# A change to a kernel

A Trainium2 kernel in Tile. Each change is traced through the code before it is run; then its result is given, and at the end why.

## The inputs

The reference program's inputs, by name, type and shape:

~~~text
L0_attn_a_x: float32 [4, 1024, 256]
L0_attn_a_W_dq: float32 [128, 256]
L0_attn_a_W_uq: float32 [256, 128]
L0_attn_a_W_dkv: float32 [128, 256]
L0_attn_a_W_uk: float32 [256, 128]
L0_attn_a_W_uv: float32 [256, 128]
L0_attn_a_W_o: float32 [256, 256]
L0_attn_b_conv_w: float32 [256, 4]
L0_attn_b_Wq: float32 [256, 128]
L0_attn_b_Wk: float32 [256, 128]
L0_attn_b_Wv: float32 [256, 256]
L0_attn_b_Wb: float32 [256, 4]
L0_attn_b_Wg: float32 [256, 256]
L0_attn_b_norm_w: float32 [64]
L0_attn_b_Wo: float32 [256, 256]
L0_ffn_wf: float32 [256, 256]
L0_ffn_uf: float32 [256, 256]
L0_ffn_bf: float32 [256]
L0_ffn_wi: float32 [256, 256]
L0_ffn_ui: float32 [256, 256]
L0_ffn_bi: float32 [256]
L0_ffn_wc: float32 [256, 256]
L0_ffn_uc: float32 [256, 256]
L0_ffn_bc: float32 [256]
L0_ffn_wo: float32 [256, 256]
L0_ffn_uo: float32 [256, 256]
L0_ffn_bo: float32 [256]
L0_ffn_in_c: float32 [256]
~~~

## The kernel

This version passes the check below. Parts that the changes do not touch are left out, as marked.

~~~python
import math
from contextlib import ExitStack
import concourse.bass as bass
import concourse.tile as tile
from concourse import mybir
from concourse.bass import ds
from concourse.masks import make_identity
from concourse._compat import with_exitstack
F32 = mybir.dt.float32
BF16 = mybir.dt.bfloat16
AF = mybir.ActivationFunctionType
ALU = mybir.AluOpType
AX = mybir.AxisListType
PSUM = bass.MemoryType.PSUM
P = 128
B, T, C = 4, 1024, 256
KC = C // P
TT = 32
NTL = T // TT
EPS = 1e-5
NEG = -1e30
NH, HS = 16, 16
QL = KVL = 128
H, DK, DV = 4, 32, 64
class Ctx:
    pass
def attention(k, w, x):
    nc, tc = k.nc, k.tc
    NT = T // P
    NG = NH // 4
    NU = B * NG
    ROW = HS
    STEPS = [
# ... lines 34 to 37 left out
    with ExitStack() as es:
        wp = es.enter_context(tc.tile_pool(name="a_w", bufs=1))
        big = es.enter_context(tc.tile_pool(name="a_big", bufs=1))
        sm = es.enter_context(tc.tile_pool(name="a_sm", bufs=2))
        dr = es.enter_context(tc.tile_pool(name="a_dram", bufs=2, space=bass.MemoryType.DRAM))
        pys = es.enter_context(tc.tile_pool(name="a_psy", bufs=1, space=PSUM))
        pss = es.enter_context(tc.tile_pool(name="a_pss", bufs=7, space=PSUM))
# ... lines 45 to 48 left out
        def load(b):
            bt = batches[b]
            bt.xn = {}
            bt.xa = big.tile([P, NT, C], F32, tag="xa", name="xa", bufs=3)
            n = 2 if b == 0 else 4
            for q in range(NT // n):
                nc.sync.dma_start(
                    out=bt.xa[:, ds(n * q, n), :],
                    in_=x[b, ds(q * n * P, n * P), :].rearrange("(n p) d -> p n d", p=P),
                )
        load(0)
        wdqT = wp.tile([P, KC, QL], F32, name="wdqT")
        wdkvT = wp.tile([P, KC, KVL], F32, name="wdkvT")
        nc.scalar.dma_start(out=wdkvT, in_=w["W_dkvT"].rearrange("(k p) m -> p k m", p=P))
        nc.scalar.dma_start(out=wdqT, in_=w["W_dqT"].rearrange("(k p) m -> p k m", p=P))
        wq = wp.tile([P, C], F32, name="wq")
        wk = wp.tile([P, C], F32, name="wk")
        ve = wp.tile([P, C], F32, name="ve")
        mask = wp.tile([P, 512], F32, name="mask")
        nc.gpsimd.memset(mask, 0.0)
        nc.gpsimd.affine_select(
            out=mask[:, 384:], in_=mask[:, 384:], compare_op=ALU.is_ge, fill=NEG, base=0,
            pattern=[[-1, P]], channel_multiplier=1,
        )
        identb = wp.tile([P, P], BF16, name="identb")
        nc.scalar.copy(identb, k.ident)
        mb = wp.tile([P, P], BF16, name="mb")
        nc.gpsimd.memset(mb, 0.0)
        nc.gpsimd.affine_select(
            out=mb, in_=mb, compare_op=ALU.is_ge, fill=NEG, base=0,
            pattern=[[1, P]], channel_multiplier=-1,
        )
        kbuf = [wp.tile([P, T], F32, name=f"k{i}") for i in range(3)]
        qbuf = [wp.tile([P, T], F32, name=f"q{i}") for i in range(3)]
        for i, t in enumerate(kbuf + qbuf):
            (nc.vector if i % 2 else nc.gpsimd).memset(t, 0.0)
        vb = [wp.tile([P, NT, NH, 32], F32, name=f"vb{i}") for i in range(2)]
        def clear_values():
            for t in vb:
                nc.gpsimd.memset(t, 0.0)
                nc.gpsimd.memset(t[:, :, :, ROW : ROW + 1], 1.0)
        prep = sm.tile([P, 4, 512], F32, tag="p", name="prep", bufs=3).rearrange("p j t -> p (j t)")
# ... lines 91 to 96 left out
        neg = sm.tile([P, 4, 512], F32, tag="p", name="neg", bufs=3).rearrange("p j t -> p (j t)")
# ... lines 98 to 104 left out
        for t in kbuf:
            nc.sync.dma_start(out=t[ds(ROW, 4, step=32), :], in_=neg)
        ps = pss.tile([P, KC, P], F32, tag="s", name="ps_wq")
        for kc in range(KC):
            nc.tensor.transpose(ps[:, kc, :], wuq[:, kc, :], k.ident)
        nc.scalar.activation(wq, ps.rearrange("p k m -> p (k m)"), AF.Copy, scale=1.0 / math.sqrt(HS))
        ps = pss.tile([P, KVL], F32, tag="s", name="ps_p1")
        for kc in range(KC):
            nc.tensor.matmul(ps, wuq[:, kc, :], wuk[:, kc, :], start=kc == 0, stop=kc == KC - 1)
        nc.scalar.copy(p1, ps)
        ps = pss.tile([P, C], F32, tag="s", name="ps_ke")
        nc.tensor.matmul(ps, p1, wdq, start=True, stop=True)
        nc.scalar.copy(wk, ps)
        ps = pss.tile([P, C], F32, tag="s", name="ps_ve")
# ... lines 119 to 121 left out
        def stats(b, c):
            bt = batches[b]
            st = sm.tile([P, 2, 6], F32, tag="stats", name="stats")
            mv = sm.tile([P, 2, 2], F32, tag="mv", name="mv")
            rs = sm.tile([P, 2], F32, tag="rs", name="rs")
# ... lines 127 to 132 left out
            for i in range(2):
                xn = sm.tile([P, C], F32, tag="xn", name="xn", bufs=4)
# ... lines 135 to 138 left out
        def first_norm(n):
            bt = batches[0]
            mv = sm.tile([P, 4, 2], F32, tag="mv4", name="mv4")
            rs = sm.tile([P, 4], F32, tag="rs4", name="rs4")
            for i in range(4):
                st = sm.tile([P, 2, 6], F32, tag="stats", name="stats")
# ... lines 145 to 148 left out
            for i in range(4):
                xn = sm.tile([P, C], F32, tag="xn", name="xn", bufs=4)
# ... lines 151 to 154 left out
        def turn(b, c, after=False):
            bt = batches[b]
            if c == 0 and not after:
                bt.xnT = big.tile([P, KC, NT, P], F32, tag="xnT", name="xnT")
            ps = pss.tile([P, KC, 2, P], F32, tag="s", name="ps_ln")
# ... lines 160 to 168 left out
        def latent(b, n, name, wt):
            bt = batches[b]
            if n == 0:
                setattr(bt, name, big.tile([P, T], F32, tag=name, name=name))
            ps = pss.tile([P, 512], F32, tag="s", name="ps_lat")
            for kc in range(KC):
                nc.tensor.matmul(
                    ps, wt[:, kc, :], bt.xnT[:, kc, ds(4 * n, 4), :].rearrange("p n t -> p (n t)"),
                    start=kc == 0, stop=kc == KC - 1,
                )
            nc.scalar.copy(getattr(bt, name)[:, ds(n * 512, 512)], ps)
        def vals(b, j):
            bt = batches[b]
            ps = pss.tile([P, 2, C], F32, tag="s", name="ps_v")
            for i in range(2):
                nc.tensor.matmul(ps[:, i, :], bt.ckv[:, ds((j + i) * P, P)], ve, start=True, stop=True)
            nc.scalar.copy(
                vb[b % 2][:, ds(j, 2), :, 0:HS], ps.rearrange("p n (h d) -> p n h d", d=HS)
            )
        def feature(b, mc, n, name, wt, src):
            bt = batches[b]
            if mc == n == 0:
                setattr(bt, name, big.tile([P, KC, T], F32, tag=name, name=name))
            ps = pss.tile([P, 512], F32, tag="s", name="ps_f")
            nc.tensor.matmul(
                ps, wt[:, ds(mc * P, P)], getattr(bt, src)[:, ds(n * 512, 512)], start=True, stop=True
            )
            nc.scalar.copy(getattr(bt, name)[:, mc, ds(n * 512, 512)], ps)
        def heads(i, n=None):
# ... lines 198 to 203 left out
            for j in range(4):
                for dst, src, by in ((u.k, bt.kall, nc.sync), (u.q, bt.qall, nc.scalar)):
# ... lines 206 to 208 left out
                    )
        def normed(b, after=False):
            out = [lambda c=c: stats(b, c) for c in range(0, NT, 2)]
            for i, c in enumerate(range(0, NT, 2)):
                out.insert(min(2 * i + 2, len(out)), lambda c=c: turn(b, c, after))
            return out
# ... lines 215 to 227 left out
        def first_cells(g):
            f = k.f
            ps = pss.tile([P, KC], F32, tag="s", name="ps_z0")
# ... lines 231 to 236 left out
            if g == "c":
                nc.vector.scalar_tensor_tensor(f["zc"], ps, 2.0, f["bc"], ALU.mult, ALU.add)
            else:
                nc.vector.tensor_tensor(f["z" + g], ps, f["b" + g], ALU.add)
        def rows(j):
            return ds(32 * j, 32)
        def quad(i, s):
            first = units[i + 1] if i + 1 < NU else None
            second = units[i] if i >= 0 else None
            qt, c0, n, half, kt = STEPS[s]
            if second is not None:
                p = sm.tile([P, 4, 512], F32, tag="p", name="p", bufs=3)
                second.p[s] = p
                q0 = 512 - n
            if first is not None and s == 0:
                first.m = sm.tile([P, 2, 4, 4], F32, tag="m", name="m")
                first.m0 = sm.tile([P, 4, 4], F32, tag="m0", name="m0")
            kinds = []
            if first is None or second is None:
                kinds.append([(first is not None, j) for j in range(4)])
            else:
                kinds += [[(False, 2), (True, 0), (False, 3), (True, 1)]]
                kinds += [[(False, 0), (True, 2), (False, 1), (True, 3)]]
            def make(kind):
                tiles = []
                diag = kt >= 4 * half
                for one, j in kind:
                    ps = pss.tile([P, 512], F32, tag="s", name="ps_s1" if one else "ps_s2")
                    tiles.append(ps)
                    if diag and not one:
                        nc.tensor.matmul(ps[:, :P], identb, mb, start=True, stop=True)
                for (one, j), ps in zip(kind, tiles):
                    if one:
                        nc.tensor.matmul(
                            ps[:, :n], first.q[rows(j), ds(qt * P, P)], first.k[rows(j), ds(c0, n)],
                            start=True, stop=True,
                        )
                    else:
                        nc.tensor.matmul(
                            ps[:, :n], second.k[rows(j), ds(kt * P, P)],
                            second.q[rows(j), ds(half * 512 + q0, n)], start=not diag, stop=True,
                            skip_group_check=diag,
                        )
                for (one, j), ps in zip(kind, tiles):
                    if not one:
                        nc.scalar.activation(p[:, j, q0:], ps[:, :n], AF.Exp)
                        continue
                    if c0 + n == (qt + 1) * P:
                        junk = sm.tile([P, 512], BF16, tag="junk", name="junk")
                        nc.vector.tensor_tensor_reduce(
                            out=junk[:, :n], in0=ps[:, :n], in1=mask[:, 512 - n :], scale=1.0,
                            scalar=-3e38 if qt < 4 else first.m0[:, j, qt - 4 : qt - 3],
                            op0=ALU.add, op1=ALU.max, accum_out=first.m[:, qt // 4, j, qt % 4 : qt % 4 + 1],
                        )
                    else:
                        nc.vector.tensor_reduce(
                            first.m0[:, j, qt - 4 : qt - 3], ps[:, :n], AX.X, ALU.max
                        )
            make(kinds[0])
            yield
            for kind in kinds[1:]:
                make(kind)
            yield
        def greatest(i, half):
            u = units[i]
            ps = pss.tile([16, P], F32, tag="s", name="ps_m")
            nc.tensor.transpose(ps, u.m[:, half].rearrange("p j q -> p (j q)"), k.ident)
            mT = sm.tile([16, P], F32, tag="mT", name="mT")
            nc.scalar.copy(mT, ps)
            d = dr.tile([16, P], F32, tag="md", name="md")
            nc.sync.dma_start(out=d, in_=mT)
            nc.sync.dma_start(
                out=u.q[ds(ROW, 4, step=32), ds(half * 512, 512)],
                in_=d.rearrange("(j q) t -> j (q t)", j=4),
            )
        def values(i, s):
            u = units[i]
            _, _, n, half, kt = STEPS[s]
            q0 = 512 - n
            last = kt == 4 * half + 3
            if kt == 0:
                u.y = pys.tile([P, 512], F32, tag="y", name="ps_y")
            for j in range(4):
                nc.tensor.matmul(
                    u.y[ds(32 * j, 32), q0:], vb[u.b % 2][:, kt, 4 * u.g + j, :], u.p[s][:, j, q0:],
                    start=kt == 0, stop=last,
                )
            if last:
                u.ys = sm.tile([P, 512], F32, tag="ys", name="ys")
                nc.scalar.copy(u.ys, u.y)
        def weighed(i, half):
            u = units[i]
            xa = batches[u.b].xa
            pt = pss.tile([P, 4, 4, 32], F32, tag="s", name="ps_yT")
# ... lines 331 to 334 left out
            rec = sm.tile([P, 4, 4], F32, tag="rec", name="rec")
            nc.vector.reciprocal(rec, pt[:, :, :, ROW])
            yt = sm.tile([P, 4, 4, HS], F32, tag="yt", name="yt")
# ... lines 338 to 347 left out
        LAG = 2
        with tc.manual_schedule():
            def first_half(n):
                return [
                    lambda: turn(0, 4 * n), lambda: turn(0, 4 * n + 2),
                    lambda: latent(0, n, "ckv", wdkvT), lambda: latent(0, n, "qd", wdqT),
                    lambda: feature(0, 0, n, "kall", wk, "ckv"),
                    lambda: feature(0, 0, n, "qall", wq, "qd"),
                    lambda: heads(0, n),
                ]
# ... lines 358 to 374 left out
            LONG = (1, 3, 4, 5, 6, 7, 8, 9)
# ... lines 376 to 422 left out
def feed_and_delta(k, w, out):
    nc, tc, f = k.nc, k.tc, k.f
    GT = 8
    SUB = 7
    LAG = GT + SUB + 3
    W = TT + 1
    with ExitStack() as es:
        wp = es.enter_context(tc.tile_pool(name="d_w", bufs=1))
        hp = es.enter_context(tc.tile_pool(name="d_h", bufs=3))
        big = es.enter_context(tc.tile_pool(name="d_big", bufs=1))
        sm = es.enter_context(tc.tile_pool(name="d_sm", bufs=1))
        kp = es.enter_context(tc.tile_pool(name="d_keep", bufs=LAG))
        io = es.enter_context(tc.tile_pool(name="d_io", bufs=2))
        gp = es.enter_context(tc.tile_pool(name="d_g", bufs=6))
        cp = es.enter_context(tc.tile_pool(name="d_cell", bufs=4))
        dr = es.enter_context(tc.tile_pool(name="d_dram", bufs=2, space=bass.MemoryType.DRAM))
        pps = es.enter_context(tc.tile_pool(name="d_ps", bufs=3, space=PSUM))
        pzu = es.enter_context(tc.tile_pool(name="d_psz", bufs=1, space=PSUM))
        pq = es.enter_context(tc.tile_pool(name="d_ps4", bufs=1, space=PSUM))
        four = pq.tile([P, 4, 512], F32, tag="ps4", name="four")
        pz, po, pd = (four[:, :, ds(i * DV, DV)] for i in range(3))
        pa = four[:, :, ds(3 * DV, 2 * TT)]
        wa = wp.tile([P, KC, 2 * P + C], F32, name="wa")
        wg = wp.tile([P, KC, C + H], F32, name="wg")
        wo = wp.tile([P, KC, C], F32, name="wo")
        cw = wp.tile([P, KC, 4], F32, name="cw")
        normw = wp.tile([P, 1], F32, name="normw")
# ... lines 450 to 457 left out
        half = wp.tile([P, H], F32, name="half")
        nc.gpsimd.memset(half, 0.5)
        mp = wp.tile([P, TT], F32, name="mp")
# ... lines 461 to 466 left out
        sb = wp.tile([P, B, DV], F32, name="sb")
        nc.gpsimd.memset(sb, 0.0)
        hist = wp.tile([P, KC, B, 3], F32, name="hist")
        nc.gpsimd.memset(hist, 0.0)
        BT = 4
        BL = BT * TT
        blocks = [Ctx() for _ in range(NTL // BT)]
        tiles = [Ctx() for _ in range(NTL)]
        groups = [Ctx() for _ in range(NTL // GT)]
        kept = dr.tile([NTL, P, C + P], F32, name="kept")
        def enter(n):
            bl = blocks[n]
            bl.x = io.tile([P, BT, C], F32, tag="xb", name="xb", bufs=1)
            for b in range(B):
                nc.sync.dma_start(
                    out=bl.x[ds(b * TT, TT)],
                    in_=k.x2[b, ds(n * BL, BL), :].rearrange("(c t) d -> t c d", t=TT),
                )
        def stats(o, i):
            st = sm.tile([P, 2, 6], F32, tag="stats", name="stats")
            o.mv = sm.tile([P, 2, 2], F32, tag="mv", name="mv", bufs=2)
            for j in range(2):
                nc.vector.bn_stats(st[:, j, :], o.x[:, 2 * i + j, :])
                nc.vector.bn_aggr(o.mv[:, j, :], st[:, j, :])
        def spread(o):
            rs = o.rs = sm.tile([P, 2, 2], F32, tag="rs", name="rs")
            nc.gpsimd.tensor_scalar(rs[:, :, 0], o.mv[:, :, 1], EPS, None, ALU.add)
            nc.gpsimd.tensor_tensor(rs[:, :, 0], rs[:, :, 0], k.mhalf[:, 0:2], ALU.pow)
            nc.gpsimd.tensor_tensor(rs[:, :, 1], o.mv[:, :, 0], rs[:, :, 0], ALU.mult)
            nc.gpsimd.tensor_scalar(rs[:, :, 1], rs[:, :, 1], -1.0, None, ALU.mult)
        def norm(o, i):
            o.xn = []
            for j in range(2):
                xn = sm.tile([P, C], F32, tag="xn", name="xn", bufs=2)
                nc.scalar.activation(
                    xn, o.x[:, 2 * i + j, :], AF.Identity, bias=o.rs[:, j, 1:2], scale=o.rs[:, j, 0:1]
                )
                o.xn.append(xn)
        def padded(n):
            bl = blocks[n]
            bl.xp = big.tile([P, KC, B, 3 + BL], F32, tag="xp", name="xp")
            nc.gpsimd.tensor_copy(bl.xp[:, :, :, 0:3], hist)
        def norm_T(n, i):
            bl = blocks[n]
            ps = pps.tile([P, KC, B, 2, TT], F32, tag="ps1", name="ps_ln")
            for j in range(2):
                for kc in range(KC):
                    nc.tensor.transpose(ps[:, kc, :, j, :], bl.xn[j][:, ds(kc * P, P)], k.ident)
            nc.scalar.copy(
                bl.xp[:, :, :, ds(3 + 2 * i * TT, 2 * TT)], ps.rearrange("p k b c t -> p k b (c t)")
            )
            if i == 1:
                nc.gpsimd.tensor_copy(hist, bl.xp[:, :, :, BL:])
        def tap(n, kc):
            bl = blocks[n]
            if kc == 0:
                bl.h = hp.tile([P, KC, BT, B, TT], F32, tag="h", name="h")
            if kc == 0:
                bl.ch = []
            bl.ch.append(gp.tile([P, B, BL], F32, tag="g", name="ch"))
            nc.scalar.activation(bl.ch[kc], bl.xp[:, kc, :, 0:BL], AF.Copy, scale=cw[:, kc, 0:1])
        def conv(n, kc):
            bl = blocks[n]
            for i in range(1, 4):
                nc.vector.scalar_tensor_tensor(
                    bl.ch[kc], bl.xp[:, kc, :, ds(i, BL)], cw[:, kc, i : i + 1], bl.ch[kc], ALU.mult, ALU.add
                )
        def silu(n, kc):
            bl = blocks[n]
            nc.scalar.activation(
                bl.h[:, kc].rearrange("p c b t -> p b c t"),
                bl.ch[kc].rearrange("p b (c t) -> p b c t", t=TT), AF.Silu,
            )
        def hT(c, kc):
            return blocks[c // BT].h[:, kc, c % BT].rearrange("p b t -> p (b t)")
        def project(dst, c, wt):
            for kc in range(KC):
                nc.tensor.matmul(dst, hT(c, kc), wt[:, kc, :], start=kc == 0, stop=kc == KC - 1)
        def keys(c):
            r = tiles[c]
            pa = pps.tile([P, 2 * P + C], F32, tag="ps1", name="ps_kqv")
            project(pa, c, wa)
            r.k = kp.tile([P, P], F32, tag="k", name="k", bufs=LAG + 1)
            r.q = sm.tile([P, P], F32, tag="q", name="q", bufs=2)
            nc.scalar.copy(r.k, pa[:, 0:P])
            nc.scalar.copy(r.q, pa[:, P : 2 * P])
            r.pa = pa
        def squares(c):
            r = tiles[c]
            r.sq = sm.tile([P, 2 * H, DK], F32, tag="sq", name="sq")
            nc.scalar.activation(r.sq.rearrange("p h d -> p (h d)"), r.pa[:, 0 : 2 * P], AF.Square)
            r.v = sm.tile([P, C], F32, tag="v", name="v", bufs=2)
            nc.scalar.copy(r.v, r.pa[:, 2 * P :])
        def gate(c):
            r = tiles[c]
            pg = pps.tile([P, C + H], F32, tag="ps1", name="ps_gb")
            project(pg, c, wg)
            r.g = sm.tile([P, C + P], F32, tag="gs", name="gs", bufs=3)
            nc.scalar.activation(r.g[:, 0:C], pg[:, 0:C], AF.Silu)
            r.b = sm.tile([P, H], F32, tag="b", name="b", bufs=3)
            nc.scalar.activation(r.b, pg[:, C:], AF.Tanh, scale=0.5)
        def lengths(c):
            r = tiles[c]
            rn = sm.tile([P, 2 * H], F32, tag="rn", name="rn")
            nc.vector.tensor_reduce(rn, r.sq, AX.X, ALU.add)
            nc.gpsimd.tensor_scalar(rn, rn, 1e-24, None, ALU.max)
            nc.gpsimd.tensor_tensor(rn[:, 0:H], rn[:, 0:H], half, ALU.pow)
            r.vk = r.kv[:, 2 * P :].rearrange("p (h d) -> p h d", d=DV)
            nc.gpsimd.tensor_tensor(
                r.vk, r.v.rearrange("p (h d) -> p h d", d=DV),
                rn[:, 0:H].unsqueeze(2).broadcast_to([P, H, DV]), ALU.mult,
            )
            r.nq = kp.tile([P, H], F32, tag="nq", name="nq", bufs=LAG + 1)
            nc.gpsimd.tensor_scalar(r.nq, rn[:, H:], EPS, None, ALU.mult)
        def turn(c):
            r = tiles[c]
            pt = pps.tile([P, 2, P], F32, tag="ps1", name="ps_T")
            nc.tensor.transpose(pt[:, 0, :], r.k, k.ident)
            nc.tensor.transpose(pt[:, 1, :], r.q, k.ident)
            r.kv = kp.tile([P, 4 * P], F32, tag="kv", name="kv")
            r.T = r.kv[:, 0 : 2 * P].rearrange("p (a t) -> p a t", a=2)
            nc.scalar.copy(r.T, pt)
        def products(c, clean):
            r, g = tiles[c], groups[c // GT]
            for b in range(B):
                cols = ds(b * TT, TT)
                for h in range(H):
                    rows = ds(DK * h, DK)
                    nc.tensor.matmul(
                        pa[cols, h, :], r.T[rows, 0, cols], r.T[rows, :, cols], start=clean, stop=True,
                        skip_group_check=True,
                    )
            if c % GT == 0:
                g.a = dr.tile([GT, H, P, W], F32, tag="ad", name="ad")
            at = sm.tile([P, H, W], F32, tag="at", name="at", bufs=2)
            nc.scalar.copy(at[:, :, TT], r.b)
            nc.scalar.copy(at[:, :, 0:TT], pa[:, :, 0:TT])
            nc.sync.dma_start(out=g.a[c % GT].rearrange("h p i -> p h i"), in_=at)
            nc.vector.tensor_tensor(
                r.g[:, C:].rearrange("p (h t) -> p h t", t=TT), pa[:, :, TT:],
                mp.unsqueeze(1).broadcast_to([P, H, TT]), ALU.mult,
            )
            nc.sync.dma_start(out=kept[c], in_=r.g)
        def fetch(g):
            g.m = big.tile([P, TT, W], F32, tag="m", name="m")
            nc.sync.dma_start(out=g.m, in_=g.a.rearrange("c h (b j) i -> (c h b) j i", b=B))
        def substitution(g):
            m = g.m
            g.c = sm.tile([P, 2, TT], F32, tag="gc", name="gc")
            diag = m.rearrange("p j i -> p (j i)")[:, ds(0, TT, step=W + 1)]
            nc.vector.tensor_scalar(g.c[:, 0], diag, 1e-24, None, ALU.max)
            nc.vector.reciprocal(g.c[:, 0], g.c[:, 0])
            nc.vector.tensor_scalar(g.c[:, 1], m[:, :, TT], -0.5, -0.5, ALU.mult, ALU.add)
            nc.vector.tensor_tensor(g.c[:, 1], g.c[:, 1], g.c[:, 0], ALU.mult)
            nc.vector.tensor_tensor(
                m[:, :, 0:TT], m[:, :, 0:TT],
                g.c[:, 1].unsqueeze(1).broadcast_to([P, TT, TT]), ALU.mult,
            )
            nc.vector.memset(diag, 1.0)
            yield 1400
            for j in range(1, TT - 1):
                n = TT - 1 - j
                t = sm.tile([P, 256], F32, tag="mt", name="mt", bufs=2)
                tv = t[:, 0 : j * n].rearrange("p (a b) -> p a b", b=n)
                nc.vector.tensor_tensor(
                    tv, m[:, 0:j, j : j + 1].broadcast_to([P, j, n]),
                    m[:, j : j + 1, j + 1 : TT].broadcast_to([P, j, n]), ALU.mult,
                )
                nc.vector.tensor_tensor(m[:, 0:j, j + 1 : TT], m[:, 0:j, j + 1 : TT], tv, ALU.add)
                if j == 1:
                    nc.gpsimd.tensor_scalar(g.c[:, 0], g.c[:, 1], -1.0, None, ALU.mult)
                yield 2 * j * n + 200
            cols = m[:, :, 0:TT]
            nc.vector.tensor_tensor(
                cols, cols, g.c[:, 0].unsqueeze(2).broadcast_to([P, TT, TT]), ALU.mult
            )
            nc.gpsimd.affine_select(
                out=cols, in_=cols, compare_op=ALU.is_ge, fill=0.0, base=0,
                pattern=[[-1, TT], [1, TT]], channel_multiplier=0,
            )
            g.d = dr.tile([GT, H, P, TT], F32, tag="md", name="md")
            nc.sync.dma_start(
                out=g.d.rearrange("c h (b j) i -> (c h b) j i", b=B), in_=m[:, :, 0:TT]
            )
            yield 1100
        TOTAL = 2500 + sum(2 * j * (TT - 1 - j) + 200 for j in range(1, TT - 1))
        def substitute(s, share):
            g, i = divmod(s - GT - 2, GT)
            if s < GT + 2 or i >= SUB or g >= len(groups):
                return
            g = groups[g]
            if i == 0 and not hasattr(g, "run"):
                g.run, g.done = substitution(g), 0
            want = TOTAL * (i + share) / SUB
            while g.done < want - 100 or (i == SUB - 1 and share == 1):
                n = next(g.run, None)
                if n is None:
                    break
                g.done += n
        def place(c):
            r, g = tiles[c], groups[c // GT]
            r.inv = sm.tile([P, H, TT], F32, tag="inv", name="inv", bufs=3)
            nc.sync.dma_start(out=r.inv, in_=g.d[c % GT].rearrange("h p i -> p h i"))
            r.g = sm.tile([P, C + P], F32, tag="gl", name="gl", bufs=2)
            nc.sync.dma_start(out=r.g, in_=kept[c])
        def from_state(t):
            r = tiles[t]
            r.z = r.kv[:, 2 * P :]
            if t == 0:
                return
            for a, dst in ((0, pz), (1, po)):
                for b in range(B):
                    cols = ds(b * TT, TT)
                    for h in range(H):
                        rows = ds(DK * h, DK)
                        nc.tensor.matmul(
                            dst[cols, h, :], r.T[rows, a, cols], sb[rows, b, :], start=a == 0, stop=a == 0,
                            skip_group_check=True,
                        )
        def less(t):
            r = tiles[t]
            if t == 0:
                return
            z = sm.tile([P, C], F32, tag="z", name="z")
            nc.vector.tensor_tensor(
                z.rearrange("p (h d) -> p h d", d=DV), r.z.rearrange("p (h d) -> p h d", d=DV), pz,
                ALU.subtract,
            )
            r.z = z
        def solve(t):
            r = tiles[t]
            pu = pzu.tile([P, C], F32, tag="zu", name="ps_u")
            for h in range(H):
                cols = ds(h * DV, DV)
                for b in range(B):
                    rows = ds(b * TT, TT)
                    nc.tensor.matmul(
                        pu[rows, cols], r.inv[rows, h, :], r.z[rows, cols], start=True, stop=True,
                        skip_group_check=True,
                    )
            r.u = sm.tile([P, C], F32, tag="u", name="u")
            nc.scalar.copy(r.u, pu)
        def state(t):
            r = tiles[t]
            if t == NTL - 1:
                return
            for h in range(H):
                for b in range(B):
                    rows = ds(b * TT, TT)
                    nc.tensor.matmul(
                        pd[ds(h * DK, DK), b, :], r.k[rows, ds(h * DK, DK)], r.u[rows, ds(h * DV, DV)],
                        start=False, stop=True, skip_group_check=True,
                    )
            nc.vector.tensor_tensor(sb, sb, pd, ALU.add)
        def within(t):
            r = tiles[t]
            for h in range(H):
                cols = ds(h * DV, DV)
                for b in range(B):
                    rows = ds(b * TT, TT)
                    nc.tensor.matmul(
                        po[rows, h, :], r.g[rows, ds(C + h * TT, TT)], r.u[rows, cols], start=False,
                        stop=True, skip_group_check=True,
                    )
            r.osq = sm.tile([P, H, DV], F32, tag="osq", name="osq")
            nc.scalar.activation(r.osq, po, AF.Square, scale=DV ** -0.5)
        def scale(t):
            r = tiles[t]
            r.og = sm.tile([P, H, DV], F32, tag="og", name="og", bufs=2)
            nc.vector.tensor_tensor(
                r.og, po, r.g[:, 0:C].rearrange("p (h d) -> p h d", d=DV), ALU.mult
            )
            ms = sm.tile([P, H], F32, tag="ms", name="ms")
            nc.vector.tensor_reduce(ms, r.osq, AX.X, ALU.add)
            nc.gpsimd.tensor_tensor(ms, ms, r.nq, ALU.add)
            nc.gpsimd.tensor_tensor(ms, ms, k.mhalf[:, 0:H], ALU.pow)
            nc.gpsimd.tensor_tensor(r.og, r.og, ms.unsqueeze(2).broadcast_to([P, H, DV]), ALU.mult)
        def turn_out(t):
            r = tiles[t]
            pt = pps.tile([P, KC, P], F32, tag="ps1", name="ps_oT")
            for kc in range(KC):
                nc.tensor.transpose(pt[:, kc, :], r.og[:, ds(2 * kc, 2), :], k.ident)
            r.oT = sm.tile([P, KC, P], F32, tag="oT", name="oT")
            nc.scalar.copy(r.oT, pt)
        def regain(n):
            bl = blocks[n]
            bl.r = io.tile([P, BT, C], F32, tag="xr", name="xr")
            for b in range(B):
                nc.sync.dma_start(
                    out=bl.r[ds(b * TT, TT)],
                    in_=k.x2[b, ds(n * BL, BL), :].rearrange("(c t) d -> t c d", t=TT),
                )
        def result(t):
            r, bl = tiles[t], blocks[t // BT]
            pf = pps.tile([P, C], F32, tag="ps1", name="ps_f")
            for kc in range(KC):
                nc.tensor.matmul(pf, r.oT[:, kc, :], wo[:, kc, :], start=kc == 0, stop=kc == KC - 1)
            y = sm.tile([P, C], F32, tag="f", name="f", bufs=2)
            nc.scalar.copy(y, pf)
            xs = bl.r[:, t % BT, :]
            nc.gpsimd.tensor_tensor(xs, xs, y, ALU.add)
            if t % BT == BT - 1:
                n = t // BT
                for b in range(B):
                    nc.sync.dma_start(
                        out=k.x3[b, ds(n * BL, BL), :].rearrange("(c t) d -> t c d", t=TT),
                        in_=bl.r[ds(b * TT, TT)],
                    )
        cells = Ctx()
        e = wp.tile([P, NTL // BT // 2, C], F32, name="e")
        def new_gates(at, width, banks, cellp):
# ... lines 778 to 780 left out
            def flush():
                now, cells.late = cells.late, []
                for a in now:
                    a()
            def begin(t, m, j):
                flush()
                if j == 0:
                    cells.act, cells.ps = [], {}
                pool, tag = banks[cells.bank % len(banks)]
                cells.bank += 1
                ps = cells.ps[j] = pool.tile([P, width], F32, tag=tag, name="ps_gate")
                for kc in range(KC):
                    nc.tensor.matmul(
                        ps, f["w" + "fic"[j]][:, kc, ds(m * P, P)], k.xnT[:, kc, t, ds(at, width)],
                        start=kc == 0, stop=t == 0 and kc == KC - 1,
                    )
                if t == 0:
                    cells.late.append(lambda: act(t, m, j))
            def end(t, m, j):
                flush()
                for kc in range(KC):
                    nc.tensor.matmul(
                        cells.ps[j], f["u" + "fic"[j]][:, kc, ds(m * P, P)], cellp.get(of[t - 1], kc),
                        start=False, stop=kc == KC - 1,
                    )
                cells.late.append(lambda: act(t, m, j))
            def act(t, m, j):
                bias = f[("z" if t == 0 else "b") + "fic"[j]]
                a = gp.tile([P, width], F32, tag="g", name="gate")
                nc.scalar.activation(
                    a, cells.ps[j], AF.Tanh, bias=bias[:, m : m + 1], scale=0.5 if j < 2 else 1.0
                )
                cells.act.append(a)
                if j == 2:
                    acts = cells.act
                    cells.late.append(lambda: combine(t, m, acts))
# ... lines 817 to 843 left out
        class OfRing:
            def new(self, new, m):
                new.append(cp.tile([P, 512], F32, tag="cell", name="cell"))
                return new[m]
            def get(self, cur, m):
                return cur[m]
        class OfPairs:
            def new(self, new, m):
                if m == 0:
                    new.append(cp.tile([P, KC, 256], F32, tag="cell", name="cell"))
                return new[0][:, m]
            def get(self, cur, m):
                return cur[0][:, m]
        of_ring, of_pairs = OfRing(), OfPairs()
        steps_banks = [(pzu, "zu"), (pps, "ps1")]
        def extra(q, cellp, new, at):
            ps = pps.tile([P, C], F32, tag="ps1", name="ps_e")
            for kc in range(KC):
                nc.tensor.matmul(
                    ps, cellp.get(new, kc)[:, ds(at, P)], f["uo"][:, kc, :], start=kc == 0, stop=kc == KC - 1
                )
            nc.vector.tensor_tensor(e[:, q % 4, :], ps, f["bo"], ALU.add)
        posns = [Ctx() for _ in range(NTL // BT)]
        def residual(q, x, name):
            posns[q].x = io.tile([P, B, C], F32, tag="xi", name=name, bufs=3)
            nc.sync.dma_start(out=posns[q].x, in_=x[:, ds(q * P, P), :].rearrange("b p d -> p b d"))
        def fed(q, b, to, bank=(pps, "ps1")):
            x = posns[q].x
            ps = bank[0].tile([P, C], F32, tag=bank[1], name="ps_h")
# ... lines 873 to 876 left out
            def add():
                h = sm.tile([P, C], F32, tag="hh", name="hh", bufs=3)
                nc.vector.tensor_tensor(h, ps, e[:, q % 4, :], ALU.add)
                owed.append(lambda: finish(h))
            def finish(h):
                nc.scalar.activation(h, h, AF.Tanh)
                nc.gpsimd.tensor_tensor(x[:, b, :], x[:, b, :], h, ALU.add)
                if b == B - 1:
                    nc.sync.dma_start(out=to[:, ds(q * P, P), :].rearrange("b p d -> p b d"), in_=x)
            return add
        owed = []
        def settle():
            while owed:
                owed.pop(0)()
        def fed_at_once(q, b, to):
            fed(q, b, to)()
            settle()
        pending = [None]
        def fed_late(q=None, b=None, to=None):
            adds = pending[0]
            pending[0] = fed(q, b, to) if q is not None else None
            settle()
            if adds is not None:
                adds()
        def both(*parts):
            return lambda: [a() for a in parts]
        LAST = (6, 7)
        def ahead(q, i):
            p = posns[q]
            x = kp.tile([P, 2, C], F32, tag="kv", name="xe")
# ... lines 907 to 909 left out
            h = kp.tile([P, 2, C], F32, tag="kv", name="he")
            for j in range(2):
                ps = pps.tile([P, C], F32, tag="ps1", name="ps_h")
# ... lines 913 to 919 left out
        def last_results(new):
            due = []
            def add(q, i, x, h):
                (nc.gpsimd if i == 0 else nc.vector).tensor_tensor(x, x, h, ALU.add)
                nc.sync.dma_start(
                    out=out[ds(2 * i, 2), ds(q * P, P), :].rearrange("b p d -> p b d"), in_=x
                )
            for q in LAST:
                ps = pps.tile([P, C], F32, tag="ps1", name="ps_e")
# ... lines 929 to 941 left out
        def turned(o, dst):
            ps = pps.tile([P, KC, 2, P], F32, tag="ps1", name="ps_ln")
            for j in range(2):
                for kc in range(KC):
                    nc.tensor.transpose(ps[:, kc, j, :], o.xn[j][:, ds(kc * P, P)], k.ident)
            nc.scalar.copy(dst, ps)
        def woven(groups, shadows):
            done = 0
            for i, g in enumerate(groups):
                g()
                upto = len(shadows) * (i + 1) // len(groups)
                for a in shadows[done:upto]:
                    a()
                done = upto
            for a in shadows[done:]:
                a()
        def last_norms():
            o = Ctx()
            def get(n):
                o.x = io.tile([P, 4, C], F32, tag="xi", name="xl", bufs=3)
                nc.sync.dma_start(
                    out=o.x, in_=k.x1[B - 1, ds(n * 512, 512), :].rearrange("(n p) d -> p n d", p=P)
                )
# ... lines 965 to 975 left out
        def second_norm(q, i):
            return [
                lambda: stats(posns[q], i), lambda: spread(posns[q]), lambda: norm(posns[q], i),
                lambda: turned(posns[q], k.xnT[:, :, ds(2 * i, 2), ds(q * P, P)]),
            ]
        with tc.manual_schedule():
            NQ = NTL // BT
# ... lines 983 to 989 left out
            LEAD = 24
# ... lines 991 to 1010 left out
            THIRD, FOURTH = 7, 15
# ... lines 1012 to 1039 left out
            SECOND = {NTL + 8 * n: n for n in range(3)}
            ONCE = 7
            def second_gates(n, banks):
                return new_gates(256 * n, 256, banks, of_pairs)
            def second_stage(n):
                parts = new_gates(256 * n, 256, [(pps, "ps1")], of_pairs)
                new = cells.new
                pair = (2 * n, 2 * n + 1)
                for j, q in enumerate(pair):
                    parts[-12 + 4 * j] = both(lambda q=q: residual(q, k.x3, "x3"), parts[-12 + 4 * j])
                parts += [lambda q=q: extra(q, of_pairs, new, q % 2 * P) for q in pair]
                parts += [lambda q=q, b=b: fed_late(q, b, out) for q in pair for b in range(B)]
                parts[-1] = both(parts[-1], fed_late, fed_late)
                return parts
            todo = []
            for s in range(NTL + LAG + 1):
                c = s if s < NTL else None
                c1 = s - 1 if 0 <= s - 1 < NTL else None
                t = s - LAG if 0 <= s - LAG < NTL else None
                t1 = s - LAG - 1 if 0 <= s - LAG - 1 < NTL else None
                tn = s - LAG + 1 if 0 <= s - LAG + 1 < NTL else None
                n, i = s // BT + 1, s % BT
                normed = n < len(blocks) and i < 2
                convolved = n < len(blocks) and i >= 2
                fill = places.get(s, [])
                if s in SECOND:
                    todo += second_stage(SECOND[s])
                if s >= NTL:
                    n_ = ONCE - s % 2
                    fill, todo = todo[:n_], todo[n_:]
                def gate_part():
                    if fill:
                        fill.pop(0)()
                feeding = feed.get(s, [])
                second = second_norm(*later[s]) if s in later else None
                soon, early = later.get(s + 1), later.get(s + 3)
                if tn is not None:
                    place(tn)
                if (s - 1) % GT == 0 and 0 < (s - 1) // GT <= len(groups):
                    fetch(groups[(s - 1) // GT - 1])
                if t is not None and t % BT == 0:
                    regain(t // BT)
                for q, b in feeding:
                    if b == 0:
                        residual(q, k.x1, "x1")
                if t is not None:
                    from_state(t)
                if c1 is not None:
                    products(c1, t is None or t == 0)
                if t is not None:
                    less(t)
                if normed:
                    spread(blocks[n])
                if second is not None:
                    second[1]()
                settle()
                if c1 is not None:
                    lengths(c1)
                if convolved:
                    tap(n, i - 2)
                if c is not None:
                    keys(c)
                else:
                    gate_part()
                    gate_part()
                substitute(s, 0.6)
                if t is not None:
                    solve(t)
                if c is not None:
                    squares(c)
                    gate(c)
                gate_part()
                if t is not None:
                    state(t)
                substitute(s, 0.8)
                if t1 is not None:
                    turn_out(t1)
                if normed:
                    if i == 0:
                        padded(n)
                    norm(blocks[n], i)
                if second is not None:
                    second[2]()
                if early is not None and early[1] == 0:
                    residual(early[0], k.x3, "x3")
                gate_part()
                if t is not None:
                    within(t)
                    scale(t)
                for j, start in enumerate((THIRD, FOURTH)):
                    if start <= s < start + 2:
# ... lines 1131 to 1134 left out
                ]
                if normed and i == 0:
                    stats(blocks[n], 1)
                if convolved:
                    conv(n, i - 2)
                for a in adds:
                    a()
                substitute(s, 1)
                if i == 3 and n + 1 < len(blocks):
                    stats(blocks[n + 1], 0)
                if t1 is not None:
                    result(t1)
                gate_part()
                while fill:
                    gate_part()
                if c is not None:
                    turn(c)
                if normed:
                    norm_T(n, i)
                if i == 2 and n + 1 < len(blocks):
                    enter(n + 1)
                if second is not None:
                    second[3]()
                if soon is not None:
                    second_norm(*soon)[0]()
                if convolved:
                    silu(n, i - 2)
            shadows = []
            for q in range(NQ):
                for i in range(2):
                    if (q, i) not in later.values():
                        if i == 0:
                            shadows.append(lambda q=q: residual(q, k.x3, "x3"))
                        shadows += second_norm(q, i)
            woven(todo, shadows)
# ... lines 1170 to 1175 left out
def model_kernel(ctx, tc, w, out):
# ... lines 1177 to 1179 left out
    const = ctx.enter_context(tc.tile_pool(name="const", bufs=1))
    dram = ctx.enter_context(tc.tile_pool(name="dram", bufs=1, space=bass.MemoryType.DRAM))
    k.ident = const.tile([P, P], F32, name="ident")
    make_identity(nc, k.ident)
    k.mhalf = const.tile([P, 8], F32, name="mhalf")
    nc.gpsimd.memset(k.mhalf, -0.5)
    k.xnT = const.tile([P, KC, B, T], F32, name="xnT")
    k.x1, k.x2, k.x3 = (dram.tile([B, T, C], F32, name=f"x{i}") for i in (1, 2, 3))
    f = k.f = {}
    for g in "fico":
        for a in "wu":
            f[a + g] = const.tile([P, KC, C], F32, name=f"ffn_{a}{g}")
    for n in ("bf", "bi", "bc", "in_c", "zf", "zi", "zc"):
        f[n] = const.tile([P, KC], F32, name=f"ffn_{n}")
    f["bo"] = const.tile([P, C], F32, name="ffn_bo")
    def load_ffn():
        for g in "fico":
            for a in "wu":
                nc.sync.dma_start(out=f[a + g], in_=w[f"{a}{g}T"].rearrange("(k p) m -> p k m", p=P))
        for n in ("bf", "bi", "bc", "in_c"):
            nc.sync.dma_start(out=f[n], in_=w[n].rearrange("(k p) -> p k", p=P))
        nc.sync.dma_start(out=f["bo"], in_=w["bo"].partition_broadcast(P))
    def scale_ffn():
        for g in "fico":
            nc.gpsimd.tensor_scalar(f["u" + g], f["u" + g], 0.5, None, ALU.mult)
        for n in ("bf", "bi"):
            nc.gpsimd.tensor_scalar(f[n], f[n], 0.5, None, ALU.mult)
# ... lines 1207 to 1209 left out
_INS = [
# ... lines 1211 to 1240 left out
def kernel(**inputs):
# ... lines 1242 to 1248 left out
    for name, of, transposed in _INS:
# ... lines 1250 to 1252 left out
        args[name] = nc.dram_tensor(
            f"in_{name}_dram", a.shape, _mybir.dt.from_np(a.dtype), kind="ExternalInput"
        ).ap()
    out = nc.dram_tensor("out_0_dram", (B, T, C), F32, kind="ExternalOutput").ap()
# ... lines 1257 to 1261 left out
~~~

## The check

Each version is built for the chip and then run in the instruction-level simulator with its race detector on. The run must end, and the outputs must be finite and agree with the reference within bounds. A version can fail by a data race, a semaphore race, a deadlock, NaN or inf, wrong values, a read of memory that it has not written, or a refusal by the build. The simulator fills memory that was never written with NaN and refuses most reads of bytes that still belong to an earlier tile. Tile gives a tile its slot at its first write; tiles of one tag take their slots in the order in which the code first writes them, while other ready work may be reordered; a deadlock over slots is found when the kernel is built.

## Change 1, to the kernel above

~~~diff
--- before.py
+++ after.py
@@ -69,14 +69,6 @@
         nc.gpsimd.affine_select(
             out=mask[:, 384:], in_=mask[:, 384:], compare_op=ALU.is_ge, fill=NEG, base=0,
             pattern=[[-1, P]], channel_multiplier=1,
-        )
-        identb = wp.tile([P, P], BF16, name="identb")
-        nc.scalar.copy(identb, k.ident)
-        mb = wp.tile([P, P], BF16, name="mb")
-        nc.gpsimd.memset(mb, 0.0)
-        nc.gpsimd.affine_select(
-            out=mb, in_=mb, compare_op=ALU.is_ge, fill=NEG, base=0,
-            pattern=[[1, P]], channel_multiplier=-1,
         )
         kbuf = [wp.tile([P, T], F32, name=f"k{i}") for i in range(3)]
         qbuf = [wp.tile([P, T], F32, name=f"q{i}") for i in range(3)]
@@ -259,12 +251,9 @@
                 kinds += [[(False, 0), (True, 2), (False, 1), (True, 3)]]
             def make(kind):
                 tiles = []
-                diag = kt >= 4 * half
                 for one, j in kind:
                     ps = pss.tile([P, 512], F32, tag="s", name="ps_s1" if one else "ps_s2")
                     tiles.append(ps)
-                    if diag and not one:
-                        nc.tensor.matmul(ps[:, :P], identb, mb, start=True, stop=True)
                 for (one, j), ps in zip(kind, tiles):
                     if one:
                         nc.tensor.matmul(
@@ -274,8 +263,7 @@
                     else:
                         nc.tensor.matmul(
                             ps[:, :n], second.k[rows(j), ds(kt * P, P)],
-                            second.q[rows(j), ds(half * 512 + q0, n)], start=not diag, stop=True,
-                            skip_group_check=diag,
+                            second.q[rows(j), ds(half * 512 + q0, n)], start=True, stop=True,
                         )
                 for (one, j), ps in zip(kind, tiles):
                     if not one:
@@ -296,6 +284,12 @@
             yield
             for kind in kinds[1:]:
                 make(kind)
+            if second is not None and kt >= 4 * half:
+                block = p[:, :, ds(q0, P)]
+                nc.gpsimd.affine_select(
+                    out=block, in_=block, compare_op=ALU.is_ge, fill=0.0, base=0,
+                    pattern=[[0, 4], [1, P]], channel_multiplier=-1,
+                )
             yield
         def greatest(i, half):
             u = units[i]
@@ -601,12 +595,13 @@
             at = sm.tile([P, H, W], F32, tag="at", name="at", bufs=2)
             nc.scalar.copy(at[:, :, TT], r.b)
             nc.scalar.copy(at[:, :, 0:TT], pa[:, :, 0:TT])
-            nc.sync.dma_start(out=g.a[c % GT].rearrange("h p i -> p h i"), in_=at)
+            nc.scalar.dma_start(out=g.a[c % GT].rearrange("h p i -> p h i"), in_=at)
             nc.vector.tensor_tensor(
                 r.g[:, C:].rearrange("p (h t) -> p h t", t=TT), pa[:, :, TT:],
                 mp.unsqueeze(1).broadcast_to([P, H, TT]), ALU.mult,
             )
-            nc.sync.dma_start(out=kept[c], in_=r.g)
+        def keep(c):
+            nc.scalar.dma_start(out=kept[c], in_=tiles[c].g)
         def fetch(g):
             g.m = big.tile([P, TT, W], F32, tag="m", name="m")
             nc.sync.dma_start(out=g.m, in_=g.a.rearrange("c h (b j) i -> (c h b) j i", b=B))
@@ -640,13 +635,14 @@
             nc.vector.tensor_tensor(
                 cols, cols, g.c[:, 0].unsqueeze(2).broadcast_to([P, TT, TT]), ALU.mult
             )
+            o = big.tile([P, TT, TT], F32, tag="mo", name="mo")
             nc.gpsimd.affine_select(
-                out=cols, in_=cols, compare_op=ALU.is_ge, fill=0.0, base=0,
+                out=o, in_=cols, compare_op=ALU.is_ge, fill=0.0, base=0,
                 pattern=[[-1, TT], [1, TT]], channel_multiplier=0,
             )
             g.d = dr.tile([GT, H, P, TT], F32, tag="md", name="md")
             nc.sync.dma_start(
-                out=g.d.rearrange("c h (b j) i -> (c h b) j i", b=B), in_=m[:, :, 0:TT]
+                out=g.d.rearrange("c h (b j) i -> (c h b) j i", b=B), in_=o
             )
             yield 1100
         TOTAL = 2500 + sum(2 * j * (TT - 1 - j) + 200 for j in range(1, TT - 1))
@@ -765,13 +761,13 @@
             nc.scalar.copy(y, pf)
             xs = bl.r[:, t % BT, :]
             nc.gpsimd.tensor_tensor(xs, xs, y, ALU.add)
-            if t % BT == BT - 1:
-                n = t // BT
-                for b in range(B):
-                    nc.sync.dma_start(
-                        out=k.x3[b, ds(n * BL, BL), :].rearrange("(c t) d -> t c d", t=TT),
-                        in_=bl.r[ds(b * TT, TT)],
-                    )
+        def store(n):
+            bl = blocks[n]
+            for b in range(B):
+                nc.sync.dma_start(
+                    out=k.x3[b, ds(n * BL, BL), :].rearrange("(c t) d -> t c d", t=TT),
+                    in_=bl.r[ds(b * TT, TT)],
+                )
         cells = Ctx()
         e = wp.tile([P, NTL // BT // 2, C], F32, name="e")
         def new_gates(at, width, banks, cellp):
@@ -1073,10 +1069,12 @@
                 feeding = feed.get(s, [])
                 second = second_norm(*later[s]) if s in later else None
                 soon, early = later.get(s + 1), later.get(s + 3)
+                if (s - 1) % GT == 0 and 0 < (s - 1) // GT <= len(groups):
+                    fetch(groups[(s - 1) // GT - 1])
                 if tn is not None:
                     place(tn)
-                if (s - 1) % GT == 0 and 0 < (s - 1) // GT <= len(groups):
-                    fetch(groups[(s - 1) // GT - 1])
+                if t1 is not None and t1 > 0 and t1 % BT == 0:
+                    store(t1 // BT - 1)
                 if t is not None and t % BT == 0:
                     regain(t // BT)
                 for q, b in feeding:
@@ -1105,6 +1103,8 @@
                 substitute(s, 0.6)
                 if t is not None:
                     solve(t)
+                if c1 is not None:
+                    keep(c1)
                 if c is not None:
                     squares(c)
                     gate(c)
@@ -1159,6 +1159,7 @@
                     second_norm(*soon)[0]()
                 if convolved:
                     silu(n, i - 2)
+            store(NTL // BT - 1)
             shadows = []
             for q in range(NQ):
                 for i in range(2):
~~~

### Trace

1. Hunks, in order.
- `identb` and `mb` leave pool `a_w`.
- `make` in `quad` loses `diag` and the bf16 mask matmul; the score matmul gets `start=True` into its own tag `s` bank.
- After the last `make`, a GpSimd `affine_select` runs in place on `p[:, :, ds(q0, P)]`, tag `p`.
- `products`: the `at` DMA moves to the scalar queue, and the DMA of `r.g` to `kept[c]` becomes `keep(c)`, also on scalar.
- `substitution`: a new tile `o`, pool `big`, tag `mo`, [128, 32, 32] F32, takes the triangle; the DMA to `g.d` reads it.
- `result` loses its stores; `store(n)` writes `k.x3`.
- Step loop: `fetch` precedes `place`; `store(t1 // BT - 1)` follows; `keep(c1)` comes after `solve`.
- After the loop: `store(NTL // BT - 1)`.

2. Is the new mask the same triangle? Partition is key `kt*128 + p`. For `kt >= 4*half`, `c0` and `n` come from hidden STEPS, but the old code added `mb` to `ps[:, :P]`, and the exponential writes `ps[:, :n]` to `p[:, j, q0:]`. The old masked columns therefore land at q0..q0+127, exactly `ds(q0, P)`. Old pattern: `[[1, P]]`, multiplier -1, keep where t - p >= 0. New pattern: `[[0, 4], [1, P]]`, multiplier -1, the same test for each of four heads. The fill turns from -1e30 before the exponential to 0.0 after it; both give 0.

3. Are all four heads written when the select runs? With only `second`, `kinds[0]` holds j = 0..3. With both, `kinds[0]` has second's j = 2, 3 and `kinds[1]` has j = 0, 1; the select follows both. It precedes the final `yield`; with both, it is in the same resumption as the last exponentials. `values` reads `u.p[s][:, j, q0:]` for every j, and with `LAG = 2` it is traced after that resumption. With `second` None the guard skips `p`. The operand is F32 in SBUF, which GpSimd may touch; it has no PSUM operand.

4. Could the unmasked exponential overflow? The row `ROW` carries the negated causal maximum (`mask` is still used in the reduction). A future key may exceed that maximum, giving exp of a positive number. Infinity needs a gap above 88. Scores are divided by `math.sqrt(HS)` from normalised inputs. The bound depends on the weights, which are not printed, so a small risk remains; a finite value is selected away, not multiplied.

5. PSUM bits: the diagonal case now has one matmul with `start=True` per bank. It clears and overwrites `ps[:, :n]`, and only `:n` is read. The other reader names of `identb` and `mb` in printed code are gone; `heads` and `weighed` are partly hidden and not guessed at.

6. `at` on the scalar queue: at bufs=2 the third copy must wait for the first DMA; Tile orders that by tile access. `fetch(g)` runs at s = 8g + 9, while `products(8g + 7)` ran at s = 8g + 8, so all eight writes of `g.a` are traced before it. The Trainium skill says issue order does not order DMAs, so the semaphore on `g.a` must do it, and Tile adds it from the DRAM tile dependency. A DMA behind the ACT copy needs its completion semaphore, which comes earlier in the same queue: no cycle.

7. `keep(c1)` with c1 = s - 1: for s = 1 it sends tile 0 after VectorE's write in `products(0)`. Tag `gs` has 3 slots; `gate(c)` comes after `keep`, so tile c takes another slot. At s = 32, c1 = 31 is still kept. Is `tiles[c].g` still the old object? `place(tn)` rebinds index s - 17, for s = 17 index 0, kept at s = 1. No clash. The read of `kept[0]` then follows its write by 16 steps.

8. `fetch` before `place` at s = 17: `fetch(groups[1])` refills `m`. Group 0 substitutes at s = 10..16, and at share 1 of i = 6 the generator is drained, so the last reader of `m` (now the select into `o`) is traced at 16. `place(0)` reads `g.d`, also written at 16. The next group's `o` comes at s = 24 and waits for the earlier DMA. `cols` has row pitch 33 and `o` has 32; both views are [128, 32, 32], and the DMA view `(c h b) j i` matches.

9. `store`: `result(4n + 3)` runs at s = 4n + 22. At s = 4n + 23, t1 = 4n + 4, so `store(n)`. First: s = 23, n = 0. Middle: s = 39, n = 4. The last s is 50, t1 = 31, `result(31)`, and the line after the loop stores block 7. Slots of `xr`: `regain(n)` at s = 4n + 18 takes the slot of n - 2, stored at 4n + 15. Closed.

10. Does any reader of `k.x3` now come before its store? The old store lay in `result`, after the `early` residual of that step; a valid early residual was thus at 4q + 23 or later, and the new store opens that step. `second_stage(n)` starts at 32 + 8n, while block 2n + 1 is stored at 8n + 27. `shadows` follow `store(7)`. Hidden entries of `later` must already have respected the old position.

11. Does `mo` fit? Bytes per partition:
- const 50944
- `d_w` 13664
- `h` 12288
- `xp` 4192, `m` 4224, `mo` 4096
- `d_sm` about 30336
- `d_keep` 9728 + 608 + 36864 = 47200
- `d_io` 24576
- `d_g` 12288
- `d_cell` 8192

The sum is 212000 against about 212,800. That leaves about 800 bytes. The hidden lines of `combine` and the weight setup may hold further tiles, so the total cannot be closed; the printed lines fit.

12. Engine neighbours: the sync queue's fetch, place and store wait only on work traced in earlier steps, and `keep` on scalar waits on the VectorE product traced before it. No wait points forward, so no deadlock shows.

13. Weighing: no ordering or value fault was found. The riskiest new access is the `store` of `k.x3` against its later reads, closed by its place ahead of `residual` and by the final `store(NTL // BT - 1)`. The main doubt is the space for `mo`, then overflow before the select. The forecast is a pass.

Verdict before the run: it passes the check (chance of passing: 80 in 100).

### Result

The version produced NaN or inf.

~~~text
NonfiniteError: dt.float32@ps_s2_518_set:[[512, 128], [1, 512]]_acted has 240 nonfinite elements, 0.3662109375%
~~~

## Trying a fix

Step 4 names this fault as a small risk: the `AF.Exp` of unmasked future keys overflows. The message's `ps_s2`, its 512 columns and its 240 nonfinite of 65536 elements (0.366 %) fit a diagonal block, where `affine_select` runs only after the exponential.

~~~diff
--- before.py
+++ after.py
@@ -268,4 +268,6 @@
                 for (one, j), ps in zip(kind, tiles):
                     if not one:
+                        if kt >= 4 * half:
+                            nc.vector.tensor_scalar(ps[:, :P], ps[:, :P], 60.0, None, ALU.min)
                         nc.scalar.activation(p[:, j, q0:], ps[:, :n], AF.Exp)
                         continue
~~~

Allowed scores less their causal maximum lie near or below 0, so a cap of 60 leaves them alone. Future keys give at most about 1e26, finite, and the select still replaces them by 0.0. The cap takes no new space; VectorE waits for the matmul and ScalarE for VectorE on the same tile, without a cycle. A second fault hidden in the later stage remains possible. Chance of passing: 88 in 100.

The patched version passed the check.

The run bears out the overflow in `AF.Exp`: with scores capped at 60.0 it ends and the outputs agree; the patched version was not run on a chip. The patch cures the fault and leaves the mask in the late select. Each diagonal `ps_s2` tile now takes a VectorE instruction that ScalarE waits for. The `mb` matmul before the exponential would also do, but takes back that part of the change.

## Why change 1 failed

The check's rule decides: no inf in what an activation writes, even in a value that is later replaced. Before the change `mb` put -1e30 under future keys ahead of `AF.Exp`, which then gave 0. Row `ROW` subtracts the causal maximum only, so nothing else bounded them. The lines that fill `neg`, which goes into that row of `kbuf`, are left out; that it holds -1 is read from its name and use. On a chip (not run) `affine_select` with `fill=0.0` should replace the inf before `values` reads `p`, so likely only the checker objects.

The trace in hindsight. Step 4 named the fault and then weighed it too lightly. It rested on "Scores are divided by `math.sqrt(HS)` from normalised inputs", but normalised inputs do not bound a product with learned weights. Its close, "a finite value is selected away", is true but does not cover an inf, which is flagged when the activation writes it, before any select.

The printed code showed the exposure. `mask` keeps future keys out of the maximum, so query 0 of a sequence is measured against a single key. Step 2's "both give 0" holds for the final tile and hides the intermediate. Step 13 then ranked space above overflow, and its "no ordering or value fault was found" and its forecast of a pass were wrong.

The recount finds 212000 bytes, about 800 spare, and the `store` steps 23 and 39 right, with block 7 stored after the last step, 50. The failing version reached the simulator, so the space doubt in step 11 is closed. The patched version keeps the change's other hunks and passes, so they hid no second fault that this check sees.

To carry over. When a mask moves from before an exponential to after it, check that the subtracted maximum also covers the elements now left unmasked. If it covers only the kept ones, treat an overflow on the way as open unless the code bounds the gap.
